# A change to a kernel

A Trainium2 kernel in Tile. Each change is traced through the code before it is run; then its result is given, and at the end why.

## The inputs

From the reference program:

~~~python
kernel_name = 'mk_decoder_preln_d2_seqx_r4_f7aed9'
~~~

The reference program's inputs, by name, type and shape:

~~~text
x: float32 [64, 128, 256]
ctx_1024: float32 [64, 128, 256]
mask_BxS2_fk1: float32 [64, 128]
L0_attn_wq: float32 [256, 256]
L0_attn_wk: float32 [256, 256]
L0_attn_wv: float32 [256, 256]
L0_attn_wo: float32 [256, 256]
L0_attn_bo: float32 [256]
L0_attn_cw1: float32 [16, 32, 1]
L0_attn_cb1: float32 [16, 32]
L0_attn_cw2: float32 [16, 32, 32]
L0_attn_cb2: float32 [16, 32]
L0_attn_cw3: float32 [16, 1, 32]
L0_attn_cb3: float32 [16, 1]
L0_xattn_Wp: float32 [256, 256]
L0_xattn_bp: float32 [256]
L0_ffn_slot_init: float32 [64, 256]
L0_ffn_slot_scale: float32 [64, 1]
L0_ffn_w1: float32 [128, 512]
L0_ffn_b1: float32 [128]
L0_ffn_w2: float32 [64, 128]
L0_ffn_b2: float32 [64]
L0_ffn_gru_wih: float32 [768, 256]
L0_ffn_gru_whh: float32 [768, 256]
L0_ffn_gru_bih: float32 [768]
L0_ffn_gru_bhh: float32 [768]
L0_ffn_wv: float32 [256, 256]
L0_ffn_bv: float32 [256]
L0_ffn_wo: float32 [256, 256]
L0_ffn_bo: float32 [256]
L0_ffn_tau: float32 [1]
L1_attn_Wqkv: float32 [256, 768]
L1_attn_bqkv: float32 [768]
L1_attn_Wproj: float32 [256, 256]
L1_attn_bproj: float32 [256]
L1_attn_w1: float32 [1, 32]
L1_attn_b1: float32 [32]
L1_attn_w2: float32 [32, 16]
L1_attn_b2: float32 [16]
L1_attn_c_param: float32 []
L1_attn_L_multiplier: float32 []
L1_xattn_Wq: float32 [256, 256]
L1_xattn_bq: float32 [256]
L1_xattn_Wk: float32 [256, 256]
L1_xattn_bk: float32 [256]
L1_xattn_Wv: float32 [256, 256]
L1_xattn_bv: float32 [256]
L1_xattn_Wo: float32 [256, 256]
L1_xattn_bo: float32 [256]
L1_ffn_w1: float32 [1024, 256]
L1_ffn_conv_w: float32 [1024, 1, 3]
L1_ffn_conv_b: float32 [1024]
L1_ffn_w2: float32 [256, 1024]
~~~

## The kernel

This version passes the check below. Parts that the changes do not touch are left out, as marked.

~~~python
from contextlib import ExitStack
import numpy as np
import concourse.bacc as bacc
import concourse.bass as bass
import concourse.tile as tile
from concourse import bass_utils, mybir
from concourse.masks import make_identity
F = mybir.dt.float32
BF = mybir.dt.bfloat16
AF = mybir.ActivationFunctionType
ALU = mybir.AluOpType
AX = mybir.AxisListType
D = 256
H = 16
DH = 16
S = 128
WIN = 7
SLOTS = 64
GB = 4
HID = 1024
MAGIC = 12582912.0
NEG = -1.0e30
CONV_PE = (0, 1, 3, 4, 6)
class Ctx:
    pass
def shift_windows(tile_ap, b, c):
    base = tile_ap[:, c, b, 0:S]
    return bass.AP(base.tensor, base.offset, [list(base.ap[0]), [1, WIN], [1, S]])
def shift_windows2(tile_ap, b, th):
    base = tile_ap[:, 0, b, 64 * th : 64 * th + 64]
    return bass.AP(
        base.tensor, base.offset,
        [list(base.ap[0]), [GB * (S + 6), 2], [1, 64], [1, WIN]],
    )
def setup(k):
    nc, a = k.nc, k.a
    res = k.res
    k.x = []
    for g in range(k.G):
        xt = res.tile([S, GB, D], F, name=f"x{g}")
        k.x.append(xt)
        src = a["x"][g * GB : (g + 1) * GB].rearrange("b l d -> l b d")
        if g == 0:
            nc.sync.dma_start(out=xt, in_=src)
    k.ident = res.tile([128, 128], F, name="ident")
    make_identity(nc, k.ident)
    k.identb = res.tile([128, 128], BF, name="identb")
    make_identity(nc, k.identb)
    k.ones = res.tile([128, 128], F, name="ones")
    nc.gpsimd.memset(k.ones, 1.0)
    k.expo = res.tile([128, GB], F, name="expo")
    nc.gpsimd.memset(k.expo, -0.5)
def load(k, pool, name, eng=None):
    ap = k.a[name]
    t = pool.tile(list(ap.shape), F, name="t_" + name)
    (eng or k.nc.sync).dma_start(out=t, in_=ap)
    return t
def load_row(k, pool, name, parts=128):
    ap = k.a[name]
    t = pool.tile([parts, ap.shape[0]], F, name="t_" + name)
    k.nc.gpsimd.dma_start(out=t, in_=ap.partition_broadcast(parts))
    return t
def psum(k):
    return k.ps.tile([128, 512], F, tag="ps", name="ps")
def psum2(k):
    return k.sc.tile([128, 2, 512], F, tag="sc", name="sc")
def ln_stats(k, pool, g):
    nc = k.nc
    st = pool.tile([S, GB, 6], F, tag="ln_st", name="ln_st")
    mv = pool.tile([S, GB, 2], F, tag="ln_mv", name="ln_mv")
    ve = pool.tile([S, GB], F, tag="ln_ve", name="ln_ve")
    rs = pool.tile([S, GB], F, tag="ln_rs", name="ln_rs")
    for b in range(GB):
        nc.vector.bn_stats(st[:, b, :], k.x[g][:, b, :])
        nc.vector.bn_aggr(mv[:, b, :], st[:, b, :])
    nc.vector.tensor_scalar(ve, mv[:, :, 1], 1e-5, None, ALU.add)
    nc.gpsimd.tensor_tensor(rs, ve, k.expo, ALU.pow)
    return mv, rs
def layernorm(k, pool, g, out):
    mv, rs = ln_stats(k, pool, g)
    for b in range(GB):
        k.nc.vector.tensor_scalar(
            out[:, b, 0:D], k.x[g][:, b, :], mv[:, b, 0:1], rs[:, b : b + 1],
            ALU.subtract, ALU.mult,
        )
def transpose_group(k, src, dst):
    nc = k.nc
    for kc in range(2):
        p = psum(k)
        for b in range(GB):
            nc.tensor.transpose(
                p[:, b * S : (b + 1) * S], src[:, b, kc * 128 : (kc + 1) * 128], k.ident
            )
        if kc == 0:
            nc.scalar.copy(dst[:, kc, :], p)
        else:
            nc.vector.tensor_copy(dst[:, kc, :], p)
def project(k, out, w, c0, cn, rhsT, n0, n):
    for kc in range(2):
        k.nc.tensor.matmul(
            out, w[:, kc, c0 : c0 + cn], rhsT[:, kc, n0 : n0 + n],
            start=(kc == 0), stop=(kc == 1),
        )
def out_project(k, out, aT, w):
    for kc in range(2):
        k.nc.tensor.matmul(out, aT[:, kc, :], w[:, kc, :], start=(kc == 0), stop=(kc == 1))
def prep_window(k, pool):
    nc, a = k.nc, k.a
    w = Ctx()
    w.wq = load(k, pool, "a_wq")
    w.wk = load(k, pool, "a_wk")
    w.wv = load(k, pool, "a_wv")
    w.wo = load(k, pool, "a_wo")
    w.bo = load_row(k, pool, "a_bo")
    w.gather = pool.tile([128, GB, GB, 8], F, name="gather")
# ... lines 116 to 120 left out
    w.spread = pool.tile([128, GB, 128], F, name="spread")
    for b in range(GB):
        four = pool.tile([128, 4, GB * 8], F, name="four", tag="four", bufs=1)
# ... lines 124 to 129 left out
    w.conn = pool.tile([128, WIN], F, name="conn")
    n = WIN * H
    with k.tc.tile_pool(name="connw", bufs=1) as cp:
# ... lines 133 to 139 left out
        h1 = cp.tile([n, 32], F, name="h1")
        nc.vector.scalar_tensor_tensor(h1, cw1, pos[:, 0:1], cb1, ALU.mult, ALU.add)
        nc.scalar.activation(h1, h1, AF.Gelu)
        pr = cp.tile([n, 32, 32], F, name="pr")
# ... lines 144 to 147 left out
        h2 = cp.tile([n, 32], F, name="h2")
# ... lines 149 to 152 left out
        cw = cp.tile([n, 1], F, name="cw")
        nc.vector.tensor_reduce(cw, h2, AX.X, ALU.add)
        nc.vector.tensor_tensor(cw, cw, cb3, ALU.add)
        dg = cp.tile([128, n], F, name="dg")
# ... lines 157 to 160 left out
        e = cp.tile([S, WIN, H], F, name="ce")
        pv = p[:, 0:n].rearrange("p (w h) -> p w h", h=H)
        m = cp.tile([S, H], F, name="cm")
# ... lines 164 to 166 left out
        sm = cp.tile([S, H], F, name="csm")
# ... lines 168 to 172 left out
        mine = cp.tile([128, H], F, name="mine")
# ... lines 174 to 179 left out
def window_project(k, w, g, wp, w1, kt, vt):
# ... lines 181 to 186 left out
    xn = w1.tile([S, GB, D], F, tag="xn", name="xn")
    layernorm(k, wp, g, xn)
    nc.gpsimd.tensor_tensor(
        k.x[g], k.x[g], w.bo.unsqueeze(1).to_broadcast([S, GB, D]), ALU.add
    )
    xnT = w1.tile([128, 2, GB * S], F, tag="xnT", name="xnT")
    transpose_group(k, xn, xnT)
    qt = wp.tile([128, 2, GB, S], F, tag="qt", name="qt")
    for c in range(2):
        p = psum(k)
        project(k, p, w.wq, c * 128, 128, xnT, 0, GB * S)
        nc.scalar.activation(
            qt[:, c], p.rearrange("p (b l) -> p b l", l=S), AF.Copy, scale=0.25
        )
        p = psum(k)
        project(k, p, w.wk, c * 128, 128, xnT, 0, GB * S)
        nc.scalar.copy(kt[:, c, :, 3 : 3 + S], p.rearrange("p (b l) -> p b l", l=S))
        p = psum(k)
        project(k, p, w.wv, c * 128, 128, xnT, 0, GB * S)
        nc.scalar.copy(vt[:, c, :, 3 : 3 + S], p.rearrange("p (b l) -> p b l", l=S))
    t = Ctx()
    t.g, t.qt, t.kt, t.vt = g, qt, kt, vt
    t.scp = k.s1.tile([128, 512], F, tag="s1", name="s1")
    return t
def window_products(k, t, b, wp):
    pr = wp.tile([128, 2, WIN, S], F, tag="pr", name="pr")
    for c in range(2):
        k.nc.gpsimd.tensor_tensor(
            pr[:, c], shift_windows(t.kt, b, c),
            t.qt[:, c, b, :].unsqueeze(1).to_broadcast([128, WIN, S]), ALU.mult,
        )
    return pr
def window_scores(k, w, t, b, pr):
    for th in range(2):
        for c in range(2):
            q = 2 * th + c
            k.nc.tensor.matmul(
                t.scp[32 * q : 32 * q + 32, 0 : WIN * 64],
                w.gather[:, b].rearrange("p b h -> p (b h)"),
                pr[:, c, :, 64 * th : 64 * th + 64],
                start=(b == 0), stop=(b == GB - 1),
            )
def window_softmax(k, w, t, wp, w1):
    nc = k.nc
    sv = t.scp[:, 0 : WIN * 64].rearrange("p (w l) -> p l w", l=64)
    def over(x):
        return x.unsqueeze(2).to_broadcast([128, 64, WIN])
    m = wp.tile([128, 64], F, tag="m", name="m")
    nc.vector.tensor_reduce(m, sv, AX.X, ALU.max)
    e = wp.tile([128, 64, WIN], F, tag="e", name="e")
    nc.vector.tensor_tensor(e, sv, over(m), ALU.subtract)
    nc.scalar.activation(e, e, AF.Exp)
    ec = wp.tile([128, 64, WIN], F, tag="ec", name="ec")
    nc.vector.tensor_tensor(ec, e, w.conn.unsqueeze(1).to_broadcast([128, 64, WIN]), ALU.mult)
    se = wp.tile([128, 64], F, tag="se", name="se")
    sc = wp.tile([128, 64], F, tag="scn", name="scn")
    nc.vector.tensor_reduce(se, e, AX.X, ALU.add)
    nc.vector.tensor_reduce(sc, ec, AX.X, ALU.add)
    nc.vector.scalar_tensor_tensor(se, se, 1e-9, sc, ALU.mult, ALU.add)
    nc.vector.reciprocal(se, se)
    t.fw = wp.tile([128, 64, WIN], F, tag="fw", name="fw")
    nc.vector.tensor_tensor(t.fw, ec, over(se), ALU.mult)
def window_values(k, w, t, b, wp):
    nc = k.nc
    oT = wp.tile([128, 2, S], F, tag="oT", name="oT")
    bc = [psum2(k) for _ in range(2)]
    for th in range(2):
        for c in range(2):
# ... lines 255 to 259 left out
    for th in range(2):
        pv = wp.tile([128, 2, 64, WIN], F, tag="pv", name="pv")
# ... lines 262 to 269 left out
def window_out(k, w, t, b, oT):
    xb = k.x[t.g][:, b, :]
    py = psum(k)
    out_project(k, py[:, 0:D], oT, w.wo)
    k.nc.vector.tensor_tensor(xb, py[:, 0:D], xb, ALU.add)
def stage_window(k, w):
    nc = k.nc
    with k.tc.tile_pool(name="wa", bufs=2) as wp, k.tc.tile_pool(name="wa1", bufs=1) as w1:
        pads = []
        for i in range(4):
            pad = w1.tile([128, 2, GB, S + 6], F, name=f"pad{i}")
            nc.gpsimd.memset(pad, 0.0)
            pads.append(pad)
        prev = None
        for g in range(k.G + 1):
            t = None
            if g < k.G:
                i = 2 * (g % 2)
                t = window_project(k, w, g, wp, w1, pads[i], pads[i + 1])
            if prev is not None:
                window_softmax(k, w, prev, wp, w1)
            last = None
            for b in range(GB):
                if t is not None:
                    pr = window_products(k, t, b, wp)
                if prev is not None:
                    oT = window_values(k, w, prev, b, wp)
                if t is not None:
                    window_scores(k, w, t, b, pr)
                if prev is not None:
                    if last is not None:
                        window_out(k, w, prev, b - 1, last)
                    last = oT
            if prev is not None:
                window_out(k, w, prev, GB - 1, last)
            prev = t
class Batch:
    pass
class Heads:
    def __init__(self, paired):
        self.paired = paired
        self.step = S + 16 if paired else S
        self.base = [(self.step * c + 16 if c % 2 else self.step * c) if paired else S * c for c in range(4)]
        self.size = self.base[3] + S + 16
    def head(self, c, r):
        return 8 * (c // 2) + 2 * r + c % 2 if self.paired else 4 * c + r
    def extra(self, nm, r0):
        base = nm[:, 0:1]
        return bass.AP(base.tensor, base.offset + 16 + 32 * r0, [list(base.ap[0]), [32, 2], [self.step, 4]])
def score_burst(k, first, second):
    t = k.sc.tile([128, 4, 512], F, tag="sc", name="sc")
    for c in range(4):
        for rr in range(2):
            for side, job in enumerate((first, second)):
                if job is None:
                    continue
                b, hf = job
                r = hf * 2 + rr
                rows = slice(32 * r, 32 * r + 32)
                st, mv = (b.qt, b.kt) if side == 0 else (b.kt, b.q2)
                k.nc.tensor.matmul(
                    t[:, side * 2 + rr, c * S : (c + 1) * S], st[rows, c, :], mv[rows, c, :],
# ... lines 332 to 334 left out
def score_max(k, pool, t, job, bias_s):
    nc = k.nc
    b, hf = job
    src = t[:, 0:2, :]
    if bias_s is not None:
        sb = pool.tile([S, 2, 512], F, tag="sb", name="sb")
        nc.vector.tensor_tensor(sb, src, bias_s[:, hf * 2 : hf * 2 + 2, :], ALU.add)
        src = sb
    nc.vector.tensor_reduce(
        b.lay.extra(b.nm, hf * 2),
        src.rearrange("p r (c m) -> p r c m", m=S), AX.X, ALU.max, negate=True,
    )
def score_exp(k, pool, w1, t, job, bias_t):
    nc = k.nc
    b, hf = job
    src = t[:, 2:4, :]
    e = (w1 if hf else pool).tile([S, 2, 512], F, tag=f"e{hf}", name=f"e{hf}")
    if bias_t is not None:
        nc.vector.tensor_tensor(e, src, bias_t[:, hf * 2 : hf * 2 + 2, :], ALU.add)
        src = e
    nc.scalar.activation(e, src, AF.Exp)
    b.e[hf] = e
def shift_query(k, pool, b):
    nc = k.nc
    pt = psum(k)
    for c in range(4):
        nc.tensor.transpose(
            pt[:, c * S : (c + 1) * S], b.nm[:, b.lay.base[c] : b.lay.base[c] + S], k.ident
        )
    b.q2 = pool.tile([128, 4, S], F, tag="q2", name="q2")
    nc.vector.tensor_tensor(b.q2, pt.rearrange("p (c l) -> p c l", l=S), b.qt, ALU.add)
def weigh_values(k, pool, b):
    nc = k.nc
    av = psum(k)
    for c in range(4):
        for r in range(4):
            nc.tensor.matmul(
                av[32 * r : 32 * r + 32, c * S : (c + 1) * S], b.va[:, b.lay.head(c, r), :],
                b.e[r // 2][:, r % 2, c * S : (c + 1) * S], start=True, stop=True,
            )
    b.avs = pool.tile([128, 4, S], F, tag="avs", name="avs")
    nc.scalar.copy(b.avs, av.rearrange("p (c l) -> p c l", l=S))
def divide(k, pool, b):
# ... lines 378 to 380 left out
        nc.tensor.transpose(tv[:, c * S : (c + 1) * S], b.avs[:, c, :], k.ident)
    avv = tv.rearrange("p (h i) -> p h i", i=32)
    rec = pool.tile([S, H], F, tag="rec", name="rec")
    nc.vector.reciprocal(rec, avv[:, :, 16])
    if b.row_scale is not None:
        nc.vector.tensor_scalar(rec, rec, b.row_scale, None, ALU.mult)
    b.ao = pool.tile([S, H, DH], F, tag="ao", name="ao")
    nc.vector.tensor_tensor(
        b.ao, avv[:, :, 0:16], rec.unsqueeze(2).to_broadcast([S, H, DH]), ALU.mult
    )
def turn_output(k, pool, b):
    nc = k.nc
    p = psum(k)
    aof = b.ao.rearrange("p h d -> p (h d)")
    for kc in range(2):
        nc.tensor.transpose(p[:, kc * S : (kc + 1) * S], aof[:, kc * 128 : (kc + 1) * 128], k.ident)
    b.aT = pool.tile([128, 2, S], F, tag="aT", name="aT")
    nc.scalar.copy(b.aT, p[:, 0 : 2 * S].rearrange("p (c l) -> p c l", l=S))
def finish_batch(k, b, wo):
    py = psum(k)
    out_project(k, py[:, 0:D], b.aT, wo)
    b.fin(py[:, 0:D])
def attention_stage(k, pool, w1, prep, wo, lay, bias_s=None, bias_t=None):
    nms = []
    for i in range(2):
        t = w1.tile([S, lay.size], F, name=f"negmax{i}")
        k.nc.gpsimd.memset(t, 0.0)
        nms.append(t)
    bs = {}
    def start(n):
        b = bs[n] = prep(n)
        b.lay = lay
        b.nm = nms[n % 2]
        b.e = [None, None]
    def at(j, lag):
        n, odd = divmod(j - lag, 2)
        return bs.get(n) if not odd else None
    start(0)
    for j in range(2 * k.NB + 9):
        n, hf = divmod(j, 2)
        first = (bs[n], hf) if n < k.NB else None
        m, mf = divmod(j - 3, 2)
        second = (bs[m], mf) if 0 <= m < k.NB else None
        if first or second:
            t = score_burst(k, first, second)
            if first:
                score_max(k, w1, t, first, bias_s)
            if second:
                score_exp(k, pool, w1, t, second, bias_t)
        if at(j, 5):
            weigh_values(k, pool, at(j, 5))
        if at(j, 6):
            divide(k, pool, at(j, 6))
        if at(j, 7):
            turn_output(k, pool, at(j, 7))
        if at(j, 8):
            finish_batch(k, bs.pop((j - 8) // 2), wo)
        if hf == 0 and n + 1 < k.NB:
            start(n + 1)
        if hf == 1 and n < k.NB:
            shift_query(k, pool, bs[n])
def load_group(k, pool, g):
    cx = pool.tile([S, GB, D], F, tag="cx", name="cx")
    k.nc.sync.dma_start(
        out=cx, in_=k.a["ctx"][g * GB : (g + 1) * GB].rearrange("b l d -> l b d")
    )
    return cx
def stage_cross0(k, w):
    nc = k.nc
    with k.tc.tile_pool(name="wb", bufs=2) as wp, k.tc.tile_pool(name="wb1", bufs=1) as w1, \
            k.tc.tile_pool(name="wb3", bufs=3) as w3:
        qps, kps, vas = [], [], []
        for i in range(2):
            qp = w1.tile([S, H, 32], F, name=f"qp{i}")
            nc.gpsimd.memset(qp, 0.0)
            nc.gpsimd.memset(qp[:, :, 17:18], 1.0)
            qps.append(qp)
            kp = w1.tile([S, H, 32], F, name=f"kp{i}")
            nc.gpsimd.memset(kp, 0.0)
            nc.gpsimd.memset(kp[:, :, 16:17], 1.0)
            kps.append(kp)
        for i in range(4):
            va = w1.tile([S, H, 32], F, name=f"va{i}")
            nc.gpsimd.memset(va, 0.0)
            nc.gpsimd.memset(va[:, :, 16:17], 1.0)
            vas.append(va)
        cxs = {0: load_group(k, wp, 0)}
        stats = {}
        def prep(bi):
            g, b = divmod(bi, GB)
            if b == 0:
                if g + 1 < k.G:
                    cxs[g + 1] = load_group(k, wp, g + 1)
                mv, rs = ln_stats(k, wp, g)
                r4 = wp.tile([S, GB], F, tag="r4", name="r4")
# ... lines 476 to 479 left out
            qp, kp, va = qps[b % 2], kps[b % 2], vas[b]
            xb = k.x[g][:, b, :]
            nc.vector.tensor_scalar(
                qp[:, :, 0:DH], xb.rearrange("p (h d) -> p h d", d=DH),
                mv[:, b, 0:1], r4[:, b : b + 1], ALU.subtract, ALU.mult,
            )
            xm = wp.tile([S, D], F, tag="xm", name="xm")
            nc.gpsimd.tensor_scalar(xm, w.bp, mk, None, ALU.mult)
            nc.gpsimd.tensor_tensor(xb, xb, xm, ALU.add)
            cv = cxs[g][:, b, :].rearrange("p (h d) -> p h d", d=DH)
            nc.gpsimd.tensor_copy(kp[:, :, 0:DH], cv)
            nc.gpsimd.tensor_copy(kp[:, :, 17], w.mbias[:, bi : bi + 1].to_broadcast([S, H]))
            nc.gpsimd.tensor_scalar(va[:, :, 0:DH], cv, mk, None, ALU.mult)
            t = Batch()
            t.qt = w3.tile([128, 4, S], F, tag="qt", name="qt")
            t.kt = w3.tile([128, 4, S], F, tag="kt", name="kt")
            for src, dst in ((qp, t.qt), (kp, t.kt)):
                p = psum(k)
                sf = src.rearrange("p h i -> p (h i)")
                for c in range(4):
                    nc.tensor.transpose(
                        p[:, c * S : (c + 1) * S], sf[:, c * 128 : (c + 1) * 128], k.ident
                    )
                nc.scalar.copy(dst, p.rearrange("p (c l) -> p c l", l=S))
            t.va, t.row_scale = va, mk
            def fin(y):
                nc.vector.scalar_tensor_tensor(xb, y, mk, xb, ALU.mult, ALU.add)
            t.fin = fin
            return t
        attention_stage(k, wp, w1, prep, w.wp, Heads(False))
def prep_cross0(k, pool):
    nc = k.nc
    w = Ctx()
    w.wp = load(k, pool, "b_wp")
    w.bp = load_row(k, pool, "b_bp")
    w.mask = load(k, pool, "mask")
    w.mbias = pool.tile([S, k.NB], F, name="mbias")
    nc.vector.tensor_scalar(w.mbias, w.mask, 0.0, -1.0e9, ALU.is_equal, ALU.mult)
    return w
def prep_slots(k, pool):
    nc = k.nc
    w = Ctx()
    w.w1 = pool.tile([128, 2, 128], F, name="c_w1x")
    nc.sync.dma_start(out=w.w1, in_=k.a["c_w1"][:, 0:2, :])
    w.w2 = load(k, pool, "c_w2")
    w.wih = load(k, pool, "c_wih")
    w.b2 = load_row(k, pool, "c_b2")
    w.bo = load_row(k, pool, "c_bo")
    w.c1 = pool.tile([128, 1], F, name="c_c1")
    w.itau = pool.tile([128, 1], F, name="c_itau")
    w.wvo = pool.tile([128, 2, D], F, name="c_wvo")
    w.bvo = pool.tile([128, D], F, name="c_bvo")
    w.crz = pool.tile([128, 2 * D], F, name="c_crz")
    w.ghn = pool.tile([128, D], F, name="c_ghn")
    w.bin = pool.tile([128, D], F, name="c_bin")
    w.hs = pool.tile([128, D], F, name="c_hs")
    with k.tc.tile_pool(name="slotw", bufs=1) as cp:
        tau = load_row(k, cp, "c_tau")
        ta = cp.tile([128, 1], F, name="ta")
# ... lines 539 to 541 left out
        w1s = cp.tile([128, 2, 128], F, name="w1s")
# ... lines 543 to 547 left out
        wv = load(k, cp, "c_wv")
        wo = load(k, cp, "c_wo")
        bv = load(k, cp, "c_bv")
        bih = load_row(k, cp, "c_bih")
        bhh = load_row(k, cp, "c_bhh")
        nc.vector.tensor_scalar(w.hs, si, ss[:, 0:1], None, ALU.mult)
        hsT = cp.tile([128, 2, 128], F, name="hsT")
# ... lines 555 to 560 left out
        sm = cp.tile([128, 2], F, name="smean")
        nc.vector.tensor_reduce(sm, hsT[:, :, 0:SLOTS], AX.X, ALU.add)
        nc.vector.tensor_scalar(sm, sm, 1.0 / SLOTS, None, ALU.mult)
        p = psum(k)
        for kc in range(2):
# ... lines 566 to 571 left out
        nc.vector.tensor_tensor(w.crz, p, bih[:, 0 : 2 * D], ALU.add)
        nc.vector.tensor_tensor(w.crz, w.crz, bhh[:, 0 : 2 * D], ALU.add)
        p = psum(k)
        out_project(k, p[:, 0:D], hsT, whh[:, :, 2 * D : 3 * D])
        nc.vector.tensor_tensor(w.ghn, p[:, 0:D], bhh[:, 2 * D : 3 * D], ALU.add)
        nc.vector.tensor_scalar(w.ghn, w.ghn, 0.5, None, ALU.mult)
        nc.vector.tensor_copy(w.bin, bih[:, 2 * D : 3 * D])
        for i in range(2):
            p = psum(k)
            for kc in range(2):
                nc.tensor.matmul(
                    p[:, 0:D], wv[:, kc, i * 128 : (i + 1) * 128], wo[:, kc, :],
                    start=(kc == 0), stop=(kc == 1),
                )
            nc.scalar.copy(w.wvo[:, i, :], p[:, 0:D])
        bvb = cp.tile([128, 2, 128], F, name="bvb")
        for kc in range(2):
            nc.vector.tensor_scalar(bvb[:, kc, :], k.ones, bv[:, kc : kc + 1], None, ALU.mult)
        p = psum(k)
        out_project(k, p[:, 0:D], bvb, wo)
        nc.scalar.copy(w.bvo, p[:, 0:D])
    return w
def slots_route(k, w, g, wp):
    nc = k.nc
    xn = wp.tile([S, GB, D + 1], F, tag="xn", name="xn")
    nc.gpsimd.memset(xn[:, :, D : D + 1], 1.0)
    layernorm(k, wp, g, xn)
    nc.gpsimd.tensor_tensor(
        k.x[g], k.x[g], w.bo.unsqueeze(1).to_broadcast([S, GB, D]), ALU.add
    )
    xnT = wp.tile([128, 2, GB * S], F, tag="xnT", name="xnT")
    transpose_group(k, xn, xnT)
    p = psum(k)
    project(k, p, w.w1, 0, 128, xnT, 0, GB * S)
    hT = wp.tile([128, GB * S], F, tag="hT", name="hT")
    nc.scalar.activation(hT, p, AF.Gelu, bias=w.c1[:, 0:1])
    p = psum(k)
    for b in range(GB):
        nc.tensor.matmul(
            p[:, b * SLOTS : (b + 1) * SLOTS], hT[:, b * S : (b + 1) * S], w.w2,
            start=True, stop=True,
        )
    lg = wp.tile([S, GB, SLOTS], F, tag="lg", name="lg")
    nc.vector.tensor_tensor(
        lg, p[:, 0 : GB * SLOTS].rearrange("p (b s) -> p b s", s=SLOTS),
        w.b2.unsqueeze(1).to_broadcast([S, GB, SLOTS]), ALU.add,
    )
    nc.vector.tensor_scalar(lg, lg, w.itau[:, 0:1], None, ALU.mult)
    m8 = wp.tile([S, GB, 8], F, tag="m8", name="m8")
    al = wp.tile([S, GB, SLOTS], F, tag="al", name="al")
    e = wp.tile([S, GB, SLOTS], F, tag="e", name="e")
    for b in range(GB):
        nc.vector.max(m8[:, b], lg[:, b])
        nc.vector.match_replace(al[:, b], m8[:, b], lg[:, b], -3.0e38)
    nc.vector.tensor_tensor(al, al, lg, ALU.not_equal)
    nc.vector.tensor_tensor(
        e, lg, m8[:, :, 0:1].to_broadcast([S, GB, SLOTS]), ALU.subtract
    )
    nc.scalar.activation(e, e, AF.Exp)
    nc.vector.tensor_tensor(al, al, e, ALU.mult)
    den = wp.tile([S, GB], F, tag="den", name="den")
    nc.vector.tensor_reduce(den, al, AX.X, ALU.add)
    nc.vector.reciprocal(den, den)
    nc.vector.tensor_tensor(
        al, al, den.unsqueeze(2).to_broadcast([S, GB, SLOTS]), ALU.mult
    )
    return xn, al
def slots_update(k, w, g, xn, al, pb, wp):
    nc = k.nc
    p = psum(k)
    for j in range(2):
        b = pb * 2 + j
        nc.tensor.matmul(
            p[64 * j : 64 * j + 64, 0 : D + 1], al[:, b, :], xn[:, b, :],
            start=True, stop=True,
        )
    yield
    ws = wp.tile([128, 1], F, tag="ws", name="ws")
    nc.vector.tensor_scalar(ws, p[:, D : D + 1], 1e-8, None, ALU.add)
    nc.vector.reciprocal(ws, ws)
    gi = wp.tile([128, D], F, tag="gi", name="gi")
    nc.scalar.activation(gi, p[:, 0:D], AF.Copy, scale=ws[:, 0:1])
    yield
    p = psum(k)
    for kc in range(2):
# ... lines 657 to 659 left out
    nc.tensor.transpose(
        p[:, 256:384], al[:, pb * 2 : pb * 2 + 2, :].rearrange("p b s -> p (b s)"),
        k.ident,
    )
    giT = wp.tile([128, 3, 128], F, tag="giT", name="giT")
    nc.scalar.copy(giT, p[:, 0:384].rearrange("p (c l) -> p c l", l=128))
    prz = psum(k)
    out_project(k, prz, giT, w.wih[:, :, 0 : 2 * D])
    pn = psum(k)
    out_project(k, pn[:, 0:D], giT, w.wih[:, :, 2 * D : 3 * D])
    rz = wp.tile([128, 2 * D], F, tag="rz", name="rz")
    nc.vector.tensor_tensor(rz, prz, w.crz, ALU.add)
    nc.scalar.activation(rz, rz, AF.Tanh, scale=0.5)
    yield
    nn = wp.tile([128, D], F, tag="nn", name="nn")
    rg = wp.tile([128, D], F, tag="rg", name="rg")
    nc.vector.tensor_tensor(nn, pn[:, 0:D], w.bin, ALU.add)
    nc.vector.scalar_tensor_tensor(rg, rz[:, 0:D], 1.0, w.ghn, ALU.add, ALU.mult)
    nc.gpsimd.tensor_tensor(nn, nn, rg, ALU.add)
    nc.scalar.activation(nn, nn, AF.Tanh)
    nc.gpsimd.tensor_tensor(rg, w.hs, nn, ALU.subtract)
    nc.vector.scalar_tensor_tensor(
        rg, rz[:, D : 2 * D], 1.0, rg, ALU.add, ALU.mult
    )
    nc.vector.scalar_tensor_tensor(nn, rg, 0.5, nn, ALU.mult, ALU.add)
    yield
    p = psum(k)
    for kc in range(2):
        nc.tensor.transpose(
            p[:, kc * 128 : (kc + 1) * 128], nn[:, kc * 128 : (kc + 1) * 128], k.ident
        )
    sT = wp.tile([128, 2, 128], F, tag="sT", name="sT")
    nc.scalar.copy(sT, p[:, 0:256].rearrange("p (c l) -> p c l", l=128))
    p = psum(k)
    out_project(k, p[:, 0:D], sT, w.wvo)
    sv = wp.tile([128, D], F, tag="sv", name="sv")
    nc.vector.tensor_tensor(sv, p[:, 0:D], w.bvo, ALU.add)
    yield
    po = psum2(k)
    for j in range(2):
        nc.tensor.matmul(
            po[:, j, 0:D], giT[64 * j : 64 * j + 64, 2, :], sv[64 * j : 64 * j + 64, :],
            start=True, stop=True,
        )
    xs = k.x[g][:, pb * 2 : pb * 2 + 2, :]
    nc.vector.tensor_tensor(xs, po[:, :, 0:D], xs, ALU.add)
def stage_slots(k, w):
    with k.tc.tile_pool(name="wc", bufs=2) as wp, k.tc.tile_pool(name="wc4", bufs=4) as wq:
        prev = None
        for g in range(k.G + 1):
            cur = slots_route(k, w, g, wp) if g < k.G else None
            if prev is not None:
                parts = [slots_update(k, w, g - 1, *prev, pb, wq) for pb in range(GB // 2)]
                while parts:
                    parts = [q for q in parts if next(q, q) is not q]
            prev = cur
def prep_proj(k, pool, s):
    w = Ctx()
    w.wq = load(k, pool, s + "_wq")
    w.wk = load(k, pool, s + "_wk")
    w.wv = load(k, pool, s + "_wv")
    w.wo = load(k, pool, s + "_wo")
    bq = load(k, pool, s + "_bq")
    bk = load(k, pool, s + "_bk")
    w.par = pool.tile([128, 2], F, name=s + "_par")
    w.parq = pool.tile([128, 2], F, name=s + "_parq")
    w.bq = pool.tile([128, 2, 2], F, name=s + "_bqs")
    w.bk = pool.tile([128, 2, 2], F, name=s + "_bks")
    iv = k.ident.rearrange("p (r par i) -> p par r i", par=2, i=DH)
    k.nc.vector.tensor_reduce(w.par, iv, AX.XY, ALU.add)
    k.nc.vector.tensor_scalar(w.parq, w.par, 0.25, None, ALU.mult)
    one = k.ident.rearrange("p (r par i) -> p par r i", par=2, i=DH)[:, :, :, 0]
    for par in range(2):
        o = pool.tile([128, 1], F, name=f"{s}_one{par}")
        k.nc.vector.tensor_reduce(o, one[:, 1 - par], AX.X, ALU.add)
        k.nc.vector.tensor_scalar(w.bq[:, :, par], bq, w.parq[:, par : par + 1], None, ALU.mult)
        k.nc.vector.tensor_scalar(
            w.bk[:, :, par], bk, w.par[:, par : par + 1], o[:, 0:1], ALU.mult, ALU.add
        )
    w.bv = load_row(k, pool, s + "_bv")
    w.bo = load_row(k, pool, s + "_bo")
    return w
def prep_fire(k, pool):
    nc = k.nc
    bt = pool.tile([S, 4, 4, S], F, name="bias_t")
    bs = pool.tile([S, 4, 4, S], F, name="bias_s")
    with k.tc.tile_pool(name="firew", bufs=1) as cp:
        w1 = load(k, cp, "f_w1")
# ... lines 748 to 752 left out
        thr = cp.tile([128, 1], F, name="thr")
        nc.scalar.activation(thr, lm, AF.Abs, scale=512.0)
        pn = cp.tile([128, 32], F, name="pn")
        nd = cp.tile([128, 32, S], F, name="nd")
# ... lines 757 to 776 left out
        for hq in range(2):
            p = psum2(k)
            for t in range(32):
                for qq in range(2):
# ... lines 781 to 801 left out
def stage_attn(k, w, cross, bias=None):
    nc = k.nc
    pre = "we" if cross else "wd"
    bias_t, bias_s = bias if bias is not None else (None, None)
    with k.tc.tile_pool(name=pre, bufs=2) as wp, k.tc.tile_pool(name=pre + "1", bufs=1) as w1:
        vas = []
        for i in range(2):
            va = w1.tile([S, GB, H, 32], F, name=f"{pre}va{i}")
# ... lines 810 to 813 left out
        def group_project(g):
            xn = w1.tile([S, GB, D], F, tag="xn", name="xn")
            cx = load_group(k, w1, g) if cross else None
            layernorm(k, wp, g, xn)
            nc.gpsimd.tensor_tensor(
                k.x[g], k.x[g], w.bo.unsqueeze(1).to_broadcast([S, GB, D]), ALU.add
            )
            yield
            xnT = w1.tile([128, 2, GB * S], F, tag="xnT", name="xnT")
            transpose_group(k, xn, xnT)
            if cross:
                kvT = w1.tile([128, 2, GB * S], F, tag="kvT", name="kvT")
                transpose_group(k, cx, kvT)
            else:
                kvT = xnT
            yield
            qt = wp.tile([128, 4, GB * S], F, tag="qt", name="qt")
            kt = wp.tile([128, 4, GB * S], F, tag="kt", name="kt")
            for dst, wt, src, sc, bi in (
                (qt, w.wq, xnT, w.parq, w.bq), (kt, w.wk, kvT, w.par, w.bk)
            ):
                for cc in range(2):
                    p = psum(k)
                    project(k, p, wt, cc * 128, 128, src, 0, GB * S)
                    for par in range(2):
                        nc.scalar.activation(
                            dst[:, 2 * cc + par], p, AF.Identity,
                            scale=sc[:, par : par + 1], bias=bi[:, cc, par : par + 1],
                        )
                    yield
            va = vas[g % 2]
            for b2 in range(2):
# ... lines 846 to 859 left out
                if b2 == 0:
                    yield
            proj[g] = qt, kt, va
        def advance(g, parts):
            for _ in range(parts):
                if g in pending and next(pending[g], pending) is pending:
                    del pending[g]
        def prep(bi):
            g, b = divmod(bi, GB)
            if bi == 0:
# ... lines 870 to 878 left out
            t.va, t.row_scale = va[:, b], None
            xb = k.x[g][:, b, :]
            t.fin = lambda y: nc.vector.tensor_tensor(xb, y, xb, ALU.add)
            return t
        attention_stage(k, wp, w1, prep, w.wo, Heads(True), bias_s, bias_t)
def quant_weight(k, cp, src, wq, n):
    nc = k.nc
    ra = cp.tile([128, 1], F, tag="ra", name="ra")
    nc.vector.tensor_reduce(ra, src, AX.X, ALU.add, apply_absolute_value=True)
    rb = cp.tile([128, 128], F, tag="rb", name="rb")
# ... lines 889 to 891 left out
    ws = k.fw.tile([128, 1], F, name=f"ws{n}")
    nc.vector.tensor_scalar(ws, p[:, 0:1], 1.0 / (HID * D), 1e-5, ALU.mult, ALU.max)
    iw = cp.tile([128, 1], F, tag="iw", name="iw")
    nc.vector.reciprocal(iw, ws)
    nc.vector.tensor_scalar(src, src, iw[:, 0:1], MAGIC, ALU.mult, ALU.add)
    nc.vector.tensor_scalar(src, src, MAGIC, None, ALU.subtract)
    nc.vector.tensor_scalar(wq, src, 1.0, -1.0, ALU.min, ALU.max)
    return ws
def prep_bitnet(k, pool):
    nc = k.nc
    w = Ctx()
    k.fw = pool
    w.w1 = pool.tile([128, 2, HID], BF, name="g_w1q")
    w.w2 = pool.tile([128, 8, D], BF, name="g_w2q")
    w.cw = pool.tile([128, 8, 3], F, name="g_cws")
    w.cb = load(k, pool, "g_cb")
    w.ws2 = pool.tile([128, 1], F, name="g_ws2")
    with k.tc.tile_pool(name="bitw", bufs=1) as cp:
        s1 = load(k, cp, "g_w1")
        s2 = load(k, cp, "g_w2")
        cw = load(k, cp, "g_cw")
        ws1 = quant_weight(k, cp, s1, w.w1.rearrange("p c n -> p (c n)"), 1)
        ws2 = quant_weight(k, cp, s2, w.w2.rearrange("p c n -> p (c n)"), 2)
        nc.vector.tensor_scalar(
            w.cw.rearrange("p j t -> p (j t)"), cw, ws1[:, 0:1], None, ALU.mult
        )
        nc.vector.tensor_scalar(w.ws2, ws2, 1.0 / 127.0, None, ALU.mult)
    return w
def tap_matrices(k, w, pool):
    w.taps = pool.tile([128, len(CONV_PE), 3, 128], F, name="taps")
    for i, j in enumerate(CONV_PE):
        for t in range(3):
            k.nc.gpsimd.tensor_scalar(
                w.taps[:, i, t, :], k.ident, w.cw[:, j, t : t + 1], None, ALU.mult
            )
def bcast_rows(k, wp, col, tag):
    nc = k.nc
    dg = wp.tile([128, GB, 128], F, tag=tag, name=tag)
    for b in range(GB):
        nc.gpsimd.tensor_scalar(dg[:, b], k.ident, col[:, b : b + 1], None, ALU.mult)
    p = psum(k)
    nc.tensor.matmul(p, k.ones, dg.rearrange("p b l -> p (b l)"), start=True, stop=True)
    return p
def bitnet_in(k, w, g, wp):
    nc = k.nc
    xn = wp.tile([S, GB, D], F, tag="xn", name="xn")
    layernorm(k, wp, g, xn)
    cl = wp.tile([S, GB], F, tag="cl", name="cl")
    nc.vector.tensor_reduce(cl, xn, AX.X, ALU.max, apply_absolute_value=True)
    nc.vector.tensor_scalar(cl, cl, 1e-5, None, ALU.max)
    sc = wp.tile([S, GB], F, tag="sc", name="scl")
    nc.vector.reciprocal(sc, cl)
    nc.vector.tensor_scalar(sc, sc, 127.0, None, ALU.mult)
    nc.vector.tensor_scalar(cl, cl, 1.0 / 127.0, None, ALU.mult)
    for b in range(GB):
        nc.vector.tensor_scalar(
            xn[:, b], xn[:, b], sc[:, b : b + 1], MAGIC, ALU.mult, ALU.add
        )
    nc.gpsimd.tensor_scalar(
        xn, xn, MAGIC + 127.0, MAGIC - 128.0, ALU.min, ALU.max
    )
    xq = wp.tile([S, GB, D], BF, tag="xq", name="xq")
    nc.vector.tensor_scalar(xq, xn, MAGIC, None, ALU.subtract)
    xqT = wp.tile([128, 2, GB * S], BF, tag="xqT", name="xqT")
    pb = k.ps.tile([128, 2, 512], BF, tag="ps", name="psb")
    for kc in range(2):
        for b in range(GB):
            nc.tensor.transpose(
                pb[:, kc, b * S : (b + 1) * S], xq[:, b, kc * 128 : (kc + 1) * 128],
                k.identb,
            )
    nc.scalar.copy(xqT, pb)
    p = bcast_rows(k, wp, cl, "dg")
    isb = wp.tile([128, GB, S], F, tag="isb", name="isb")
    nc.scalar.copy(isb, p.rearrange("p (b l) -> p b l", l=S))
    return xqT, isb
def bitnet_hidden(k, w, j, xqT, isb, hp):
    p = psum(k)
    project(k, p, w.w1, j * 128, 128, xqT, 0, GB * S)
    k.nc.vector.tensor_tensor(
        hp[:, :, 1 : S + 1], p.rearrange("p (b l) -> p b l", l=S), isb, ALU.mult
    )
def bitnet_conv(k, w, j, hs, hp):
    nc = k.nc
    if j in CONV_PE:
        pc = k.sc.tile([128, GB, S], F, tag="cv", name="cv")
# ... lines 978 to 998 left out
def bitnet_scale(k, w, hs, m4, wp):
    nc = k.nc
    nc.vector.tensor_tensor(m4[:, 0:2], m4[:, 0:2], m4[:, 2:4], ALU.max)
    mx = wp.tile([128, GB * S], F, tag="mx", name="mx")
# ... lines 1003 to 1008 left out
    c2 = wp.tile([S, GB], F, tag="c2", name="c2")
    nc.vector.tensor_reduce(
        c2, p.rearrange("p (b l) -> p b l", l=128), AX.X, ALU.max
    )
    nc.vector.tensor_scalar(c2, c2, 1e-5, None, ALU.max)
    s2 = wp.tile([S, GB], F, tag="s2", name="s2")
    nc.vector.reciprocal(s2, c2)
    nc.vector.tensor_scalar(s2, s2, 127.0, None, ALU.mult)
    nc.vector.tensor_scalar(c2, c2, w.ws2[:, 0:1], None, ALU.mult)
    p = bcast_rows(k, wp, s2, "dg")
    s2b = wp.tile([128, GB * S], F, tag="s2b", name="s2b")
    nc.scalar.copy(s2b, p)
    return c2, s2b
def bitnet_quant(k, j, hs, s2b, uq):
    nc = k.nc
    nc.gpsimd.tensor_tensor(hs[:, j], hs[:, j], s2b, ALU.mult)
    nc.vector.tensor_scalar(uq[:, j], hs[:, j], MAGIC, MAGIC, ALU.add, ALU.subtract)
def bitnet_out(k, w, g, uq, c2):
    nc = k.nc
    for b in range(GB):
# ... lines 1029 to 1034 left out
        nc.vector.scalar_tensor_tensor(
            k.x[g][:, b, :], p[:, 0:D], c2[:, b : b + 1], k.x[g][:, b, :],
            ALU.mult, ALU.add,
        )
# ... lines 1039 to 1041 left out
def stage_bitnet(k, w):
    nc = k.nc
    with k.tc.tile_pool(name="wf", bufs=2) as wp, k.tc.tile_pool(name="wf1", bufs=1) as w1:
        hps = []
        tap_matrices(k, w, w1)
        for i in range(4):
            hp = w1.tile([128, GB, S + 2], F, name=f"hp{i}")
            nc.gpsimd.memset(hp, 0.0)
            hps.append(hp)
        prev = None
        n = 0
        for g in range(k.G + 1):
            hs = None
            if g < k.G:
                xqT, isb = bitnet_in(k, w, g, wp)
                hs = wp.tile([128, 8, GB * S], F, tag="hs", name="hs")
                m4 = wp.tile([128, 4, GB * S], F, tag="m4", name="m4")
            if prev is not None:
                c2, s2b = bitnet_scale(k, w, *prev, wp)
                uq = w1.tile([128, 8, GB * S], BF, tag="uq", name="uq")
            for j in range(9):
                if hs is not None:
# ... lines 1064 to 1067 left out
                    if j % 2 == 0 and j > 0:
                        ab = w1.tile([128, 2, GB * S], F, tag="ab", name="ab", bufs=2)
                        nc.scalar.activation(ab, hs[:, j - 2 : j], AF.Abs)
                        nc.vector.tensor_tensor(
                            m4[:, j // 2 - 1], ab[:, 0], ab[:, 1], ALU.max
                        )
                if prev is not None and j < 8:
                    bitnet_quant(k, j, prev[0], s2b, uq)
            n += 8
            if prev is not None:
                bitnet_out(k, w, g - 1, uq, c2)
            prev = (hs, m4) if hs is not None else None
def decoder(tc, a, stages="ABCDEF"):
    k = Ctx()
    k.tc, k.nc, k.a = tc, tc.nc, a
    k.NB = a["x"].shape[0]
    k.G = k.NB // GB
    def scores(name, bufs):
        return tc.tile_pool(name=name, bufs=bufs, space=bass.MemoryType.PSUM)
    with ExitStack() as ctx:
        k.res = ctx.enter_context(tc.tile_pool(name="res", bufs=1))
        setup(k)
        with tc.tile_pool(name="w0", bufs=1) as w0:
            with scores("psP", 4) as k.ps:
                wa = prep_window(k, w0)
                wb = prep_cross0(k, w0)
                we = prep_proj(k, k.res, "e")
                wf = prep_bitnet(k, k.res)
                wc = prep_slots(k, w0)
            with scores("psA", 3) as k.ps, scores("s1A", 1) as k.s1, scores("scA", 2) as k.sc:
                stage_window(k, wa)
            k.ps = ctx.enter_context(scores("ps", 4))
            if "B" in stages:
                with scores("scB", 1) as k.sc:
                    stage_cross0(k, wb)
            if "C" in stages:
                with scores("scC", 2) as k.sc:
                    stage_slots(k, wc)
        with tc.tile_pool(name="w1", bufs=1) as w1:
            if "D" in stages:
                wd = prep_proj(k, w1, "d")
                with scores("scP", 2) as k.sc:
                    bt, bs = prep_fire(k, w1)
                with scores("scD", 1) as k.sc:
                    stage_attn(k, wd, False, (bt, bs))
        if "E" in stages:
            with scores("scE", 1) as k.sc:
                stage_attn(k, we, True)
        if "F" in stages:
            with scores("scF", 3) as k.sc:
                stage_bitnet(k, wf)
        else:
            for g in range(k.G):
                k.nc.sync.dma_start(
                    out=a["out"][g * GB : (g + 1) * GB].rearrange("b l d -> l b d"), in_=k.x[g]
                )
def _km(w):
    n = w.shape[0] // 128
    return np.ascontiguousarray(w.reshape(n, 128, -1).transpose(1, 0, 2))
PAIRED = [Heads(True).head(c, r) for c in range(4) for r in range(4)]
def _pair_rows(w):
    return np.ascontiguousarray(w.reshape(H, DH, -1)[PAIRED].reshape(w.shape))
def layouts(**i):
    i = {n: np.asarray(v) for n, v in i.items()}
    g = lambda p: {n[len(p) :]: v for n, v in i.items() if n.startswith(p)}
    A, B, C = g("L0_attn_"), g("L0_xattn_"), g("L0_ffn_")
    Dd, E, Ff = g("L1_attn_"), g("L1_xattn_"), g("L1_ffn_")
    rep = lambda v: np.ascontiguousarray(np.tile(v, (WIN, 1)))
    o = {
        "x": i["x"],
        "ctx": i["ctx_1024"],
        "mask": np.ascontiguousarray(i["mask_BxS2_fk1"].T),
        "a_wq": _km(A["wq"].T),
        "a_wk": _km(A["wk"].T),
        "a_wv": _km(A["wv"].T),
        "a_wo": _km(A["wo"].T),
        "a_bo": A["bo"],
        "a_cw1": rep(A["cw1"][:, :, 0]),
# ... lines 1146 to 1164 left out
        "c_bv": np.ascontiguousarray(C["bv"].reshape(2, 128).T),
        "c_wo": _km(C["wo"].T),
        "c_bo": C["bo"],
        "c_tau": C["tau"].reshape(1),
# ... lines 1169 to 1176 left out
        "f_w1": np.ascontiguousarray(np.tile(Dd["w1"].reshape(32, 1), (4, 1))),
        "f_b1": np.ascontiguousarray(np.tile(Dd["b1"].reshape(32, 1), (4, 1))),
        "f_w2": np.ascontiguousarray(np.tile(Dd["w2"][:, PAIRED], (4, 1))),
# ... lines 1180 to 1198 left out
_OUT = (64, 128, 256)
def kernel(**inputs):
    nc = bacc.Bacc("TRN2", target_bir_lowering=False, num_devices=1)
    arrays, aps = {}, {}
    for name, v in layouts(**inputs).items():
        v = np.ascontiguousarray(v)
        arrays[f"in_{name}_dram"] = v
        aps[name] = nc.dram_tensor(
            f"in_{name}_dram", v.shape, mybir.dt.from_np(v.dtype), kind="ExternalInput"
        ).ap()
    aps["out"] = nc.dram_tensor("out_0_dram", _OUT, F, kind="ExternalOutput").ap()
    with tile.TileContext(nc) as tc:
        decoder(tc, aps)
    r = bass_utils.run_bass_kernel_spmd(nc, [arrays], core_ids=[0])
    return r.results[0]["out_0_dram"]
~~~

## The check

Each version is built for the chip and then run in the instruction-level simulator with its race detector on. The run must end, and the outputs must be finite and agree with the reference within bounds. A version can fail by a data race, a semaphore race, a deadlock, NaN or inf, wrong values, a read of memory that it has not written, or a refusal by the build. The simulator fills memory that was never written with NaN and refuses most reads of bytes that still belong to an earlier tile. Tile gives a tile its slot at its first write; tiles of one tag take their slots in the order in which the code first writes them, while other ready work may be reordered; a deadlock over slots is found when the kernel is built. The race detector takes semaphore waits and drains, with what follows from them, as order. Queue order serves between TensorE's matmuls and transposes, except in the row-tile case below; on another engine it does not order a compute instruction's write after an earlier compute instruction's read, whatever the distance. It also counts as data races, when nothing orders them, two engines on one PSUM bank and 32-partition quadrant, reads included; two matmuls from different row tiles of one tiling mode into one bank and quadrant; and two Pool instructions in which different Q7 cores both read or both write the same 16 partitions, the cores being counted from each operand's start partition. A wait on an engine's compute instruction covers its earlier compute instructions. Most reads of SBUF or PSUM bytes last written under another tensor's name are refused, padding included.

## Change 1, to the kernel above

~~~diff
--- before.py
+++ after.py
@@ -400,7 +400,7 @@
     py = psum(k)
     out_project(k, py[:, 0:D], b.aT, wo)
     b.fin(py[:, 0:D])
-def attention_stage(k, pool, w1, prep, wo, lay, bias_s=None, bias_t=None):
+def attention_stage(k, pool, w1, prep, wo, lay, bias_s=None, bias_t=None, tick=None):
     nms = []
     for i in range(2):
         t = w1.tile([S, lay.size], F, name=f"negmax{i}")
@@ -439,16 +439,18 @@
             start(n + 1)
         if hf == 1 and n < k.NB:
             shift_query(k, pool, bs[n])
+        if tick is not None:
+            tick(j)
 def load_group(k, pool, g):
     cx = pool.tile([S, GB, D], F, tag="cx", name="cx")
     k.nc.sync.dma_start(
         out=cx, in_=k.a["ctx"][g * GB : (g + 1) * GB].rearrange("b l d -> l b d")
     )
     return cx
-def stage_cross0(k, w):
+def stage_cross0(k, w, wc):
     nc = k.nc
     with k.tc.tile_pool(name="wb", bufs=2) as wp, k.tc.tile_pool(name="wb1", bufs=1) as w1, \
-            k.tc.tile_pool(name="wb3", bufs=3) as w3:
+            k.tc.tile_pool(name="wb3", bufs=3) as w3, k.tc.tile_pool(name="wc2", bufs=2) as c2:
         qps, kps, vas = [], [], []
         for i in range(2):
             qp = w1.tile([S, H, 32], F, name=f"qp{i}")
@@ -506,7 +508,9 @@
                 nc.vector.scalar_tensor_tensor(xb, y, mk, xb, ALU.mult, ALU.add)
             t.fin = fin
             return t
-        attention_stage(k, wp, w1, prep, w.wp, Heads(False))
+        slots = Slots(k, wc, c2, w1)
+        attention_stage(k, wp, w1, prep, w.wp, Heads(False), tick=slots.tick)
+        slots.finish()
 def prep_cross0(k, pool):
     nc = k.nc
     w = Ctx()
@@ -591,43 +595,49 @@
         out_project(k, p[:, 0:D], bvb, wo)
         nc.scalar.copy(w.bvo, p[:, 0:D])
     return w
-def slots_route(k, w, g, wp):
-    nc = k.nc
-    xn = wp.tile([S, GB, D + 1], F, tag="xn", name="xn")
+def slots_route(k, w, g, wp, w1):
+    nc = k.nc
+    xn = wp.tile([S, GB, D + 1], F, tag="c_xn", name="c_xn")
     nc.gpsimd.memset(xn[:, :, D : D + 1], 1.0)
     layernorm(k, wp, g, xn)
     nc.gpsimd.tensor_tensor(
         k.x[g], k.x[g], w.bo.unsqueeze(1).to_broadcast([S, GB, D]), ALU.add
     )
-    xnT = wp.tile([128, 2, GB * S], F, tag="xnT", name="xnT")
+    yield
+    xnT = w1.tile([128, 2, GB * S], F, tag="c_xnT", name="c_xnT")
     transpose_group(k, xn, xnT)
+    yield
     p = psum(k)
     project(k, p, w.w1, 0, 128, xnT, 0, GB * S)
-    hT = wp.tile([128, GB * S], F, tag="hT", name="hT")
+    hT = w1.tile([128, GB * S], F, tag="hT", name="hT")
     nc.scalar.activation(hT, p, AF.Gelu, bias=w.c1[:, 0:1])
+    yield
     p = psum(k)
     for b in range(GB):
         nc.tensor.matmul(
             p[:, b * SLOTS : (b + 1) * SLOTS], hT[:, b * S : (b + 1) * S], w.w2,
             start=True, stop=True,
         )
-    lg = wp.tile([S, GB, SLOTS], F, tag="lg", name="lg")
+    lg = w1.tile([S, GB, SLOTS], F, tag="c_lg", name="c_lg")
     nc.vector.tensor_tensor(
         lg, p[:, 0 : GB * SLOTS].rearrange("p (b s) -> p b s", s=SLOTS),
         w.b2.unsqueeze(1).to_broadcast([S, GB, SLOTS]), ALU.add,
     )
     nc.vector.tensor_scalar(lg, lg, w.itau[:, 0:1], None, ALU.mult)
+    yield
     m8 = wp.tile([S, GB, 8], F, tag="m8", name="m8")
-    al = wp.tile([S, GB, SLOTS], F, tag="al", name="al")
-    e = wp.tile([S, GB, SLOTS], F, tag="e", name="e")
+    al = wp.tile([S, GB, SLOTS], F, tag="c_al", name="c_al")
+    e = w1.tile([S, GB, SLOTS], F, tag="c_e", name="c_e")
     for b in range(GB):
         nc.vector.max(m8[:, b], lg[:, b])
         nc.vector.match_replace(al[:, b], m8[:, b], lg[:, b], -3.0e38)
+    yield
     nc.vector.tensor_tensor(al, al, lg, ALU.not_equal)
     nc.vector.tensor_tensor(
         e, lg, m8[:, :, 0:1].to_broadcast([S, GB, SLOTS]), ALU.subtract
     )
     nc.scalar.activation(e, e, AF.Exp)
+    yield
     nc.vector.tensor_tensor(al, al, e, ALU.mult)
     den = wp.tile([S, GB], F, tag="den", name="den")
     nc.vector.tensor_reduce(den, al, AX.X, ALU.add)
@@ -695,24 +705,37 @@
     sv = wp.tile([128, D], F, tag="sv", name="sv")
     nc.vector.tensor_tensor(sv, p[:, 0:D], w.bvo, ALU.add)
     yield
-    po = psum2(k)
     for j in range(2):
+        po = psum(k)
         nc.tensor.matmul(
-            po[:, j, 0:D], giT[64 * j : 64 * j + 64, 2, :], sv[64 * j : 64 * j + 64, :],
+            po[:, 0:D], giT[64 * j : 64 * j + 64, 2, :], sv[64 * j : 64 * j + 64, :],
             start=True, stop=True,
         )
-    xs = k.x[g][:, pb * 2 : pb * 2 + 2, :]
-    nc.vector.tensor_tensor(xs, po[:, :, 0:D], xs, ALU.add)
-def stage_slots(k, w):
-    with k.tc.tile_pool(name="wc", bufs=2) as wp, k.tc.tile_pool(name="wc4", bufs=4) as wq:
-        prev = None
-        for g in range(k.G + 1):
-            cur = slots_route(k, w, g, wp) if g < k.G else None
-            if prev is not None:
-                parts = [slots_update(k, w, g - 1, *prev, pb, wq) for pb in range(GB // 2)]
-                while parts:
-                    parts = [q for q in parts if next(q, q) is not q]
-            prev = cur
+        xb = k.x[g][:, pb * 2 + j, :]
+        nc.vector.tensor_tensor(xb, po[:, 0:D], xb, ALU.add)
+class Slots:
+    def __init__(self, k, w, pool, w1):
+        self.k, self.w, self.pool, self.w1 = k, w, pool, w1
+        self.g = 0
+        self.routing, self.updating, self.routed = None, [], None
+    def tick(self, j):
+        k = self.k
+        if self.routing is None and self.g < k.G and j > 2 * (GB * self.g + GB - 1) + 8:
+            self.routing = slots_route(k, self.w, self.g, self.pool, self.w1)
+        self.updating = [q for q in self.updating if next(q, q) is not q]
+        if self.routing is not None:
+            try:
+                next(self.routing)
+            except StopIteration as stop:
+                self.updating = [
+                    slots_update(k, self.w, self.g, *stop.value, pb, self.pool)
+                    for pb in range(GB // 2)
+                ]
+                self.routing = None
+                self.g += 1
+    def finish(self):
+        while self.g < self.k.G or self.updating:
+            self.tick(1 << 30)
 def prep_proj(k, pool, s):
     w = Ctx()
     w.wq = load(k, pool, s + "_wq")
@@ -1089,20 +1112,18 @@
         setup(k)
         with tc.tile_pool(name="w0", bufs=1) as w0:
             with scores("psP", 4) as k.ps:
-                wa = prep_window(k, w0)
+                wf = prep_bitnet(k, k.res)
                 wb = prep_cross0(k, w0)
-                we = prep_proj(k, k.res, "e")
-                wf = prep_bitnet(k, k.res)
                 wc = prep_slots(k, w0)
-            with scores("psA", 3) as k.ps, scores("s1A", 1) as k.s1, scores("scA", 2) as k.sc:
-                stage_window(k, wa)
+            with tc.tile_pool(name="wA", bufs=1) as wA:
+                with scores("psQ", 4) as k.ps:
+                    wa = prep_window(k, wA)
+                with scores("psA", 3) as k.ps, scores("s1A", 1) as k.s1, scores("scA", 2) as k.sc:
+                    stage_window(k, wa)
             k.ps = ctx.enter_context(scores("ps", 4))
-            if "B" in stages:
-                with scores("scB", 1) as k.sc:
-                    stage_cross0(k, wb)
-            if "C" in stages:
-                with scores("scC", 2) as k.sc:
-                    stage_slots(k, wc)
+            with scores("scB", 1) as k.sc:
+                stage_cross0(k, wb, wc)
+        we = prep_proj(k, k.res, "e")
         with tc.tile_pool(name="w1", bufs=1) as w1:
             if "D" in stages:
                 wd = prep_proj(k, w1, "d")
~~~

### Trace

1. The hunks, in order.
- `attention_stage` gains `tick=None`, called as `tick(j)` at the end of each trip.
- `stage_cross0` takes `wc`, opens pool `wc2` (bufs=2), builds `Slots`, passes its tick and calls `finish`.
- `slots_route` becomes a generator with six bare yields. Tags become `c_xn`, `c_al` (pool `wc2`) and `c_xnT`, `hT`, `c_lg`, `c_e` (pool `wb1`, one slot each).
- `slots_update` ends with one `psum` tile per `j` in place of one `psum2` tile. `stage_slots` goes and class `Slots` comes.
- `decoder` reorders the preps, puts `prep_window` in a pool `wA` with PSUM pool `psQ`, merges stages B and C, and moves `prep_proj(..., "e")` behind `w0`.

2. Tick timing. Does routing read `k.x[g]` before cross attention finishes with it? Batch n finishes at j = 2n+8 (`at(j, 8)`, even case). For g=0 the last batch is 3, finished at j=14. The test `j > 2 * (GB * self.g + GB - 1) + 8` gives j > 14, so routing starts at 15. A middle group, g=7, has its last finish at j=70 and starts at 71. For g=15, batch 63 finishes at 134 and routing starts at 135; the loop ends at j=136. `layernorm` and the bias add of group g are traced after every `fin` of that group. Later trips touch only later groups in `prep` and `fin`. The tile accesses carry the dependencies, DVE and Pool alike.

3. Generator counts. `slots_route` has six yields, so the seventh `next` raises StopIteration with `(xn, al)`. For g=0 that is j=15 to 21, and the updates are created at 21. `slots_update` has five yields, so its steps run at 22 to 27 and it drops out at the sixth. Route 1 starts at 23 and ends at 29. Can `self.updating =` overwrite unfinished work? In `finish`, the limit on j vanishes: updates made at tick T run T+1 to T+6, and a route started at T+1 ends at T+7. By then the list is empty, with one tick to spare. The arguments `self.g` and `pb` are bound at the call, before `self.g += 1`. At the end, g=15 has had two steps at 135 and 136; `while self.g < self.k.G or self.updating` finishes the route and then the updates. No group is lost.

4. PSUM total. Stage B has `ps` 4 banks plus `scB` one tile of `[128, 4, 512]` fp32, 4 banks: 8 of 8. Had `psum2` stayed, it would have shared tag `sc` with a different shape; the new code does not call it there. In stage A, `psQ` closes before `psA` (3), `s1A` (1) and `scA` (2×2) open: 8 at most.

5. PSUM slots across ticks: can tag `ps` run out in code order? After update step 1, two tiles `p` stay live over a tick. Attention then takes `av`, `tv`, `p`, `py`, the two transposes in `prep` and `pt`, each read before the next is needed: peak 3. Step 3: part 0 leaves `pn` live; part 1 takes `p`, which the `giT` copy frees, then `prz`, then `pn`. Even counting `p` the peak is 4. Route step 2, at the same tick, adds one tile at a time over two live `pn`. Step 4 reads both `pn` before it allocates anything from `ps`. The code order itself is therefore feasible with four slots, and first writes follow it, so no cycle appears.

6. SBUF slots. `c_xn` and `c_al` have two slots; group g+1 takes the other one, and group g+2 starts after update g has ended. `hT`, `c_lg`, `c_e` and `c_xnT` have one slot and all their reads lie inside one route, and routes never overlap. The update tags (`ws`, `gi`, `giT`, `rz`, `nn`, `rg`, `sT`, `sv`) had four slots and now two; two parts each take one, and the next group's first step comes after the previous sixth. The one-slot tiles stall work but close no loop.

7. The split output matmuls. `giT[64 * j : 64 * j + 64, 2, :]` uses row tiles at 0 and 64. Do they meet in one bank? Each `po` is a new `psum` tile of 2 KiB, one bank. A later tile in the same bank waits for the old tile's release, which covers the DVE add, and that add waited for the matmul. The Trainium skill's PSUM page names different row tiles in one bank at once as a collision; the separate tiles and the release wait close this. The add has one PSUM and one SBUF input, with both SBUF views starting at partition 0.

8. SBUF space in the merged stage, bytes per partition, small tiles rounded to 32.
- `res`: x 65536, ident/identb/ones/expo 1312, e set 10496, bitnet 8416: 85760.
- `w0`: cross 3584, slots 16960: 20544.
- `wb`: cx 4096, ln 192, r4 32, xm 1024, e0 4096, q2 2048, avs 2048, rec 64, ao 1024, aT 1024: 15648, twice 31296.
- `wb1`: qp/kp/va 16384, negmax 4224, e1 4096, c_xnT 4096, hT 2048, c_lg and c_e 2048: 32896.
- `wb3`: 4096 three times, 12288.
- `wc2`: c_xn 4128, ln 192, m8 128, c_al 1024, den and ws 64, gi 1024, giT 1536, rz 2048, nn/rg/sT/sv 4096: 14240, twice 28480.
Total 211264. The Trainium skill's SBUF page gives 224 KiB less 16 KiB, about 208 KiB. It fits by about 1,500 bytes, with the e set counted even though it is made later. Left-out lines of `stage_cross0` could add a small tile; four lines that use `r4` and `mk` are unlikely to add 1.5 KiB.

9. The reordered preps. `prep_bitnet` reads `k.ones` and `psum(k)`, both present. `prep_proj` needs only `k.ident`, loads and DVE instructions, no PSUM, and `res` is still open. `we` exists before stage E. `prep_window` runs with `psQ` and its tiles live in `wA` to the end of `stage_window`. Left-out parts of `prep_window` and `prep_slots` are not judged; the old code also gave them only a four-slot `ps`.

10. Reads of unwritten bytes. `c_xn` column D is memset, columns 0 to D come from `layernorm`, which writes `out[:, b, 0:D]`. `transpose_group` reads 0 to 256 only. `po[:, 0:D]` is written in full. `al` is written by `match_replace` before `not_equal`. No stale read appears.

11. Weighing. The riskiest point is the space sum, about 1,500 bytes inside the limit; next is the four-slot `ps` tag with tiles held over ticks, closed by the peak count of step 5. Order on `k.x[g]` is closed by `j > 2 * (GB * self.g + GB - 1) + 8`. The forecast is a pass, with a build refusal for space as the main remaining risk.

Verdict before the run: it passes the check (chance of passing: 84 in 100).

### Result

The version passed the check.

## Why change 1 passed

A near version failed with a data race:

~~~text
PsumBankConflict: PSUM bank conflict (core 0): PE WRITE(ps_4787) and the earlier PE WRITE(ps_4787) both use PSUM bank 3, partitions 0-31, and nothing orders them: the earlier instruction is PE instruction #1914 and engine PE is only synchronized with PE instructions through #1891. PSUM collision: two Tensor Engine matmuls from different row tiles (stationary operands at SBUF partitions 0 and 64, tiling mode 64x128) write the same PSUM bank quadrant (partitions 0-127 and 0-127) without ordering. The PE array runs different row tiles of one tiling mode concurrently; on trn2 this is NRT error 1004 (PSUM_COLLISION) at 4 or more fp32 columns per matmul and silently wrong sums at 1-2 columns.
[cut]
~~~

From that version to this one:

~~~diff
--- before.py
+++ after.py
@@ -706,12 +706,12 @@
     nc.vector.tensor_tensor(sv, p[:, 0:D], w.bvo, ALU.add)
     yield
-    po = psum(k).rearrange("p (j d) -> p j d", d=D)
     for j in range(2):
+        po = psum(k)
         nc.tensor.matmul(
-            po[:, j], giT[64 * j : 64 * j + 64, 2, :], sv[64 * j : 64 * j + 64, :],
+            po[:, 0:D], giT[64 * j : 64 * j + 64, 2, :], sv[64 * j : 64 * j + 64, :],
             start=True, stop=True,
         )
-    xs = k.x[g][:, pb * 2 : pb * 2 + 2, :]
-    nc.vector.tensor_tensor(xs, po, xs, ALU.add)
+        xb = k.x[g][:, pb * 2 + j, :]
+        nc.vector.tensor_tensor(xb, po[:, 0:D], xb, ALU.add)
 class Slots:
     def __init__(self, k, w, pool, w1):
~~~

The easiest place to break was the end of `slots_update`. Its two matmuls read `giT[64 * j : 64 * j + 64, 2, :]`, so j = 0 uses stationary rows 0-63 and j = 1 rows 64-127. Both write all 128 output partitions.

The near version called `psum(k)` once before the loop and split that one 2 KiB bank into `po[:, j]`. Disjoint columns do not help. The message reports two PE writes to `ps_4787`, bank 3, from SBUF partitions 0 and 64 in tiling mode 64x128. Instruction #1914 is the earlier one, and PE is synchronized only through #1891. The id of the later matmul is not printed, but only these lines differ from the version that passed, and they hold the only pair in 64-row mode with stationary rows at 0 and 64, so the pair is these two.

The deciding rule stands in the message and in the Trainium skill's PSUM page: different row tiles of one tiling mode may not write one bank quadrant unordered, and TensorE queue order does not serve there.

In this version `po = psum(k)` inside the loop gives each matmul its own tile. Two live tiles never share a bank, and a reused slot waits for the release after the add that reads it. The kernel before the change was protected by `psum2(k)`, where `po[:, j, 0:D]` lay in a separate bank for each j.

On a chip. No chip run of this version is shown, and a pass in the simulator leaves that open.

The trace in hindsight. Step 7 decided it: it named the row tiles at 0 and 64 and closed them with separate tiles and the release wait, which the near version's message confirms. Recounted: route 0 runs at ticks 15 to 21 and its updates at 22 to 27; stage B uses 8 banks; the SBUF sum is 211264 of about 212,800 bytes, about 1,500 free. Step 8 partly guessed that the left-out lines add no large tile, and step 9 took the use of `k.ones` and `psum(k)` from left-out lines of `quant_weight`. The pass settles the space doubt and the feared slot cycle of step 5 for this build. Step 11 ranked space first and the `ps` slots second and did not list the row-tile pair, though the near version failed on the pair.

To carry over. When a two-bank PSUM tile is replaced by one-bank tiles, check whether its matmuls read stationary operands from different row tiles. If so, in one tiling mode and on the same partitions, each row tile needs its own PSUM bank (here its own PSUM tile), or a wait or an explicit drain between them, since disjoint columns of one bank and TensorE queue order do not protect them.
